# Cross-attention followed by a top-2 mixture-of-experts layer with a shared expert

A Trainium2 kernel in raw Bass, and a series of changes to it. Each change is traced through the code, then its result is given.

The kernel runs layer norm, masked cross-attention over `NB` = 8 batches, a second layer norm, a shared expert and routed experts, each engine in its own function of one block, with its own instruction stream. `v_proj` fills the 512 columns of `A` from `slice(H, 2 * H)`, so `H` is 512, `C` is 4, and the heads form `R` = 4 groups. In attention TensorE writes scores, transposes and products into eight PSUM banks, VectorE masks, normalises and adds residuals, ScalarE takes exponentials and copies results out, and GpSimd computes `rstd`. Full-precision products are made from high and low float32r parts in three passes. Counting semaphores alone order the engines, most waits in attention naming the number of increments that the batch and head group need.

## The inputs

The reference program's inputs, by name, type and shape:

~~~text
x: float32 [8, 112, 512]
ctx_512: float32 [8, 375, 128]
L0_xattn_Wq: float32 [512, 512]
L0_xattn_Wkv_expand: float32 [1024, 128]
L0_xattn_Wout: float32 [512, 512]
L0_ffn_gate_weight: float32 [8, 512]
L0_ffn_gate_up_weights: float32 [8, 704, 512]
L0_ffn_down_weights: float32 [8, 512, 352]
L0_ffn_shared_gate_up: float32 [1408, 512]
L0_ffn_shared_down: float32 [512, 704]
~~~

## The kernel

This version passes the check below. Parts that the changes do not touch are left out, as marked.

~~~python
import numpy as np
import concourse.bass as bass
from concourse import mybir
from concourse.alu_op_type import AluOpType as ALU
ACT = mybir.ActivationFunctionType
F32 = mybir.dt.float32
U32 = mybir.dt.uint32
I32 = mybir.dt.int32
F32R = mybir.dt.float32r
AX = mybir.AxisListType
P = 128
LN_EPS = 1e-5
MASKED = -3.0e38
class SbufMap:
    def __init__(self, nc):
        self.nc = nc
        self.at = -(-nc.sbuf_base // 32) * 32
    def region(self, nbytes):
        start, self.at = self.at, self.at + -(-nbytes // 32) * 32
        assert self.at <= self.nc.sbuf_usable_end, self.at
        return start
    def tensor(self, name, shape, dtype=F32):
        return self.inside([self.region(4 * int(np.prod(shape[1:]))), None], name, shape, dtype)
    def inside(self, cursor, name, shape, dtype=F32):
        nbytes = -(-4 * int(np.prod(shape[1:])) // 32) * 32
        t = self.nc.alloc_sbuf_tensor_at(name, shape, dtype, offset=cursor[0])
        cursor[0] += nbytes
        assert cursor[1] is None or cursor[0] <= cursor[1], name
        return t
def build(nc, x, ctxT, wqT, wkvT, woT, gateT, guT, dnT, sguT, sdnT, out):
    NB, SQ, H = x.shape
    L = ctxT.shape[0]
    C = H // P
    HD = 32
    NH = H // HD
    R = P // HD
    E = guT.shape[0]
    F = dnT.shape[1]
    FS = sdnT.shape[0]
    T = NB * SQ
    TOPK = 2
    NT = (TOPK * T + E * (P - 1)) // P
    FK = [(k, min(P, F - k)) for k in range(0, F, P)]
    FSK = [(k, min(P, FS - k)) for k in range(0, FS, P)]
    NJ = len(FSK)
    SCALE = float(np.float32(1.0) / np.sqrt(np.float32(HD)))
    assert L == P and NT == 21 and NB == 8 and R == 4
    m = SbufMap(nc)
    GU, DN = C * 2 * F, len(FK) * H
# ... lines 50 to 58 left out
    def loaded_and_split(cursor, name, shape):
        at = cursor[0]
        raw = m.inside(cursor, name, shape)
        lo = nc.alloc_sbuf_tensor_at(name + "_lo", shape, F32R, offset=at)
        return raw, (m.inside(cursor, name + "_hi", shape, F32R), lo)
    w_gate, w_gate2 = loaded_and_split(small, "w_gate", [P, C, E])
    BLK = 4
    NBLK = NB // BLK
    W = BLK * SQ
# ... lines 68 to 121 left out
    rowsum = sb("rowsum", [SQ, R, C])
    rrow = sb("rrow", [SQ, R, C])
    bn1, mv1, var1, rstd1 = (sb(n, [SQ, NB, k]) for n, k in (("bn1", 6), ("mv1", 2), ("var1", 1), ("rstd1", 1)))
    bn2, mv2, var2, rstd2 = (sb(n, [SQ, NB, k]) for n, k in (("bn2", 6), ("mv2", 2), ("var2", 1), ("rstd2", 1)))
    minus_half = sb("minus_half", [SQ, 1])
    sb = lambda name, shape, dtype=F32: m.inside(keep, name, shape, dtype)
# ... lines 128 to 150 left out
    eid_f = sb("eid_f", [1, NT])
    eid = m.inside(small, "eid", [1, NT], I32)
    bank = [nc.alloc_psum_tensor(f"bank{i}", [P, 512], F32) for i in range(8)]
    S = bank[0:4]
    A, B, CC, D = bank[4:8]
    xs_dram = nc.dram_tensor("xs_dram", [NT * P, H], F32, kind="Internal")
    ys_dram = nc.dram_tensor("ys_dram", [NT * P, H], F32, kind="Internal")
    names = (
        "x0 xrest wq wkv wo wgate ctx wsg0 wsg1 wsd0 wsd1 we we_late "
        "const zt sel zero "
        "ctx_hi ctx_lo wkv_hi wkv_lo wq_hi wq_lo wo_hi wo_lo wg_hi wg_lo wsg_hi wsg_lo wsd_hi wsd_lo "
        "bs1 st1 rs1a rs1b xn T1 xnT_hi xnT_lo Q QT K KT V Vs "
        "S ms mask exp rr prob PT probT O oT_hi oT_lo "
        "op x1 bs2 st2 rs2a rs2b x2n T2 x2T_hi x2T_lo "
        "lgT lgs lg rt rtc lexp trip rank pos scat "
        "sg ssil sact sact_hi sact_lo sdn sres "
        "pad pad_act xin Tx xs_hi xs_lo gu_hi gu_lo dn_hi dn_hi2 dn_lo dn_lo2 eg esil eact Ta aT_hi aT_lo edn ey yst fin out").split()
    s = {n: nc.alloc_semaphore(f"s_{n}") for n in names}
    s_gat = [nc.alloc_semaphore(f"s_gat{b}") for b in range(NB)]
    def chunked(b, n=H):
        return b[0:SQ, 0:n]
    def wait_alone(eng, sem, value):
        eng.wait_ge(sem, value)
        eng.nop(nofuse=True)
    with nc.Block() as block:
        @block.sync
        def _(sp):
# ... lines 178 to 184 left out
            def load_sg(j):
                k, w = FSK[j]
                for n in range(2):
                    sp.dma_start(w_sg[j % 2][:, :, n * w:(n + 1) * w], sguT[:, :, n * FS + k:n * FS + k + w])\
                        .then_inc(s[f"wsg{j % 2}"], 16)
            def load_sd(j):
                k, w = FSK[j]
                sp.dma_start(w_sd[j % 2][0:w, :], sdnT[k:k + w, :]).then_inc(s[f"wsd{j % 2}"], 16)
            for j in range(2):
# ... lines 194 to 196 left out
            sp.dma_start(xs_dram[:, :].rearrange("(n p) d -> p n d", p=P),
                         zeros[:, :].unsqueeze(1).to_broadcast([P, NT, H])).then_inc(s["zero"], 16)
            def load_gu(e, sem):
                sp.dma_start(w_gu[:, e * GU:(e + 1) * GU], guT[e].rearrange("p c f -> p (c f)")).then_inc(sem, 16)
            def load_dn(e, sem):
                k2 = F // P * P
                at = w_dn[:, e * DN:(e + 1) * DN].rearrange("p (k d) -> p k d", d=H)
                sp.dma_start(at[:, 0:k2 // P, :],
                             dnT[e, 0:k2, :].rearrange("(k p) d -> p k d", p=P)).then_inc(sem, 16)
                sp.dma_start(at[0:F - k2, k2 // P, :], dnT[e, k2:F, :]).then_inc(sem, 16)
            sp.wait_ge(s["op"], NB)
            def next_sg(j):
                sp.wait_ge(s["sg"], NBLK * (j - 1))
                load_sg(j)
            def next_sd(j):
                sp.wait_ge(s["sdn"], NB * (j - 1))
                load_sd(j)
# ... lines 214 to 232 left out
            next_sd(5)
            sp.wait_ge(s["sg"], NBLK * NJ)
            for e in range(E - n_late, E):
                load_dn(e, s["we_late"])
            def load_x(i):
                sp.dma_start(xs_in[:, :], xs_dram[bass.ds(i * P, P), :]).then_inc(s["xin"], 16)
            def store_y(i):
                sp.dma_start(ys_dram[bass.ds(i * P, P), :], y_sb[:, :]).then_inc(s["yst"], 16)
# ... lines 241 to 257 left out
        def _(pool):
            cnt = [0]
            def own(ins):
                cnt[0] += 1
                ins.then_inc(s["sel"], 1)
                pool.wait_ge(s["sel"], cnt[0])
            own(pool.memset(ident[:, :], 0.0))
            pool.affine_select(out=ident[:, :], in_=ident[:, :], compare_op=ALU.not_equal, fill=1.0, base=0,
                               pattern=[[-1, P]], channel_multiplier=1).then_inc(s["const"], 1)
            pool.memset(minus_half[:, :], -0.5).then_inc(s["const"], 1)
            pool.memset(zeros[:, :], 0.0).then_inc(s["zt"], 1)
            own(pool.memset(mask[:, :, :], 0.0))
            pool.affine_select(out=mask[:, :, :], in_=mask[:, :, :], compare_op=ALU.is_ge, fill=MASKED, base=0,
                               pattern=[[0, C], [-1, SQ]], channel_multiplier=1).then_inc(s["const"], 1)
            pool.wait_ge(s["const"], 3)
            def rstd(n, stats, var, rs, mv, own_sem, done):
                pool.wait_ge(s[stats], n + 1)
                pool.tensor_scalar(var[:, n, :], mv[:, n, 1:2], LN_EPS, 1.0, ALU.add, ALU.mult).then_inc(s[own_sem], 1)
                pool.wait_ge(s[own_sem], n + 1)
                pool.tensor_tensor(rs[:, n, :], var[:, n, :], minus_half[:, :], ALU.pow).then_inc(s[done], 1)
            for n in range(NB):
                rstd(n, "st1", var1, rstd1, mv1, "rs1a", "rs1b")
            pool.wait_ge(s["wo"], 16)
            pool.tensor_copy(w_o2[0][:, :, :], w_o[:, :, :]).then_inc(s["wo_hi"], 1)
            pool.wait_ge(s["wo_hi"], 1)
            pool.tensor_tensor(w_o2[1][:, :, :], w_o[:, :, :], w_o2[0][:, :, :].bitcast(F32), ALU.subtract)\
                .then_inc(s["wo_lo"], 1)
            own(pool.memset(tri[:, :], 1.0))
            own(pool.affine_select(out=tri[:, :], in_=tri[:, :], compare_op=ALU.is_gt, fill=0.0, base=0,
                                   pattern=[[1, SQ]], channel_multiplier=-1))
            own(pool.memset(ones[:, :], 1.0))
            own(pool.iota(down8[:, :, :], [[0, NB], [-1, E]], base=E, channel_multiplier=0,
                          allow_small_or_imprecise_dtypes=True))
            own(pool.memset(below[:, :, :], 1.0))
            own(pool.affine_select(out=below[:, :, :], in_=below[:, :, :], compare_op=ALU.is_gt, fill=0.0, base=0,
                                   pattern=[[1, E], [-1, E]], channel_multiplier=0))
            own(pool.iota(thresh[:, :, :], [[0, E], [P, T // P]], base=0, channel_multiplier=0,
                          allow_small_or_imprecise_dtypes=True))
            own(pool.iota(tile_no[:, :, :], [[1, NT], [0, E]], base=0, channel_multiplier=0,
                          allow_small_or_imprecise_dtypes=True))
            pool.memset(before[:, 0:1, :], 0.0).then_inc(s["const"], 1)
            for n in range(NB):
                rstd(n, "st2", var2, rstd2, mv2, "rs2a", "rs2b")
            pool.wait_ge(s["zero"], 16)
            pool.wait_ge(s["x2n"], NB)
            pool.wait_ge(s["pos"], 2)
            for b in range(NB):
                for k in range(TOPK):
                    pool.indirect_dma_start(
                        out=xs_dram[:, :], out_offset=bass.IndirectOffsetOnAxis(ap=slot_i[:, k, b:b + 1], axis=0),
                        in_=x2n[:, b, :], in_offset=None).then_inc(s["scat"], 16)
            def dn_parts(i, first=False):
                e = pool.value_load(eid[0:1, bass.ds(i, 1)], min_val=0, max_val=E - 1)
                w = FK[-1][1]
# ... lines 312 to 340 left out
        def _(pe):
            def transposes(dst, src):
                for c in range(C):
                    ins = pe.transpose(dst[:, c * SQ:(c + 1) * SQ], src[:, c * P:(c + 1) * P], ident[0:SQ, 0:SQ])
                return ins
            def product(dst, terms, start=True, stop=True):
                passes = [(a[i], b[j]) for a, b in terms for i, j in ((1, 0), (0, 1), (0, 0))]
                for n, (a, b) in enumerate(passes):
                    ins = pe.matmul(dst, a, b, start=start and n == 0, stop=stop and n == len(passes) - 1)
                return ins
            def both(pair, *at):
                return tuple(t[at] for t in pair)
            every = slice(None)
            def t1(n, bank_):
                pe.wait_ge(s["xn"], n + 1)
                transposes(bank_, xn[n % 2]).then_inc(s["T1"], 1)
            def q_proj(k, j, bank_):
                product(bank_[:, 0:W], [(both(w_q2, every, c, slice(j * P, (j + 1) * P)), both(xnT, every, c, every))
                                        for c in range(C)]).then_inc(s["Q"], 1)
            def k_proj(k, j, bank_):
                product(bank_[:, 0:W], [(both(w_kv2, every, slice(j * P, (j + 1) * P)),
                                         both(ctx2, every, slice(k * BLK, (k + 1) * BLK), every))]).then_inc(s["K"], 1)
            def v_proj(n):
                product(A[0:SQ, :], [(both(ctx2, every, n, every), both(w_kv2, every, slice(H, 2 * H)))])\
                    .then_inc(s["V"], 1)
            def out_proj(n, first, last):
                pe.wait_ge(s["oT_hi"], n + 1)
                pe.wait_ge(s["oT_lo"], n + 1)
                ins = product(D[0:SQ, :], [(both(oT, every, c, every), both(w_o2, every, c, every))
                                           for c in range(first, last)], first == 0, last == C)
                if last == C:
                    ins.then_inc(s["op"], 1)
            def t2(n):
                pe.wait_ge(s["x2n"], n + 1)
                for c in range(C):
                    ins = pe.transpose(B[:, c * SQ:(c + 1) * SQ], x2n[:, n, c * P:(c + 1) * P], ident[0:SQ, 0:SQ])
                ins.then_inc(s["T2"], 1)
            def scores(b):
                k, cols = b // BLK, slice(b % BLK * SQ, (b % BLK + 1) * SQ)
                pe.wait_ge(s["QT"], C * (k + 1))
                pe.wait_ge(s["KT"], C * (k + 1))
                for c in range(C):
                    for r in range(R):
                        rows = slice(HD * r, HD * (r + 1))
                        ins = pe.matmul(S[r][0:SQ, c * SQ:(c + 1) * SQ], qT[k][rows, c, cols], kT[k][rows, c, cols],
                                        start=True, stop=True)
                        if c == C - 1:
                            ins.then_inc(s["S"], 1)
            pe.wait_ge(s["const"], 3)
            for what in ("ctx_hi", "ctx_lo", "wkv_hi", "wkv_lo"):
                pe.wait_ge(s[what], 1)
            for j in range(C):
                k_proj(0, j, bank[4 + j])
            for n in range(BLK):
                t1(n, S[n])
            for what, value in (("wq_hi", 1), ("wq_lo", 1), ("xnT_hi", BLK), ("xnT_lo", BLK)):
                pe.wait_ge(s[what], value)
            for j in range(C):
                pe.wait_ge(s["KT"], j + 1)
                q_proj(0, j, bank[4 + j])
            scores(0)
            for n in range(BLK, NB):
                pe.wait_ge(s["QT"], n - BLK + 1)
                t1(n, bank[n])
            pe.wait_ge(s["xnT_hi"], BLK + 1)
            pe.wait_ge(s["xnT_lo"], BLK + 1)
            v_proj(0)
            pe.wait_ge(s["xnT_hi"], NB)
            pe.wait_ge(s["xnT_lo"], NB)
            def fill(j):
                q_proj(1, j, D)
                k_proj(1, j, CC)
            fill(0)
            for b in range(NB):
                if b + 1 < NB:
                    pe.wait_ge(s["mask"], R * (b + 1))
                    scores(b + 1)
                if 1 <= b + 1 < C:
                    pe.wait_ge(s["QT"], C + b + 1)
                    if b >= 2:
                        pe.wait_ge(s["x1"], b - 1)
                    pe.wait_ge(s["KT"], C + b + 1)
                    if b >= 1:
                        pe.wait_ge(s["oT_hi"], b)
                        pe.wait_ge(s["oT_lo"], b)
                    fill(b + 1)
                if b >= 2:
                    t2(b - 2)
                for r in range(R):
                    pe.wait_ge(s["prob"], R * b + r + 1)
                    if r == 0:
                        pe.wait_ge(s["Vs"], b + 1)
                    if r == 1 and b >= 2:
                        pe.wait_ge(s["x2T_hi"], b - 1)
                        pe.wait_ge(s["x2T_lo"], b - 1)
                    if r >= 2:
                        pe.wait_ge(s["probT"], R * b + r - 1)
                    for c in range(C):
                        ins = pe.transpose((A, B)[r % 2][0:SQ, c * SQ:(c + 1) * SQ], prob[r][:, c, :],
                                           ident[0:SQ, 0:SQ])
                    ins.then_inc(s["PT"], 1)
                    if b >= 1 and r == 1:
                        pe.wait_ge(s["QT"], C * NBLK if b >= C - 1 else C + b + 2)
                        if b >= 2:
                            pe.wait_ge(s["x1"], b - 1)
                        if b == 1:
                            pe.wait_ge(s["wo_hi"], 1)
                            pe.wait_ge(s["wo_lo"], 1)
                        out_proj(b - 1, 0, C // 2)
                    if b >= 1 and r == 3:
                        out_proj(b - 1, C // 2, C)
                pe.wait_ge(s["KT"], C * NBLK if b >= C - 1 else C + b + 2)
                for h in range(NH):
                    r, c = h % R, h // R
                    if c == 0:
                        pe.wait_ge(s["probT"], R * b + r + 1)
                    ins = pe.matmul(CC[HD * r:HD * (r + 1), c * SQ:(c + 1) * SQ], v_sb[:, h * HD:(h + 1) * HD],
                                    probT[r][:, c, :], start=True, stop=True)
                ins.then_inc(s["O"], 1)
                if b + 1 < NB:
                    v_proj(b + 1)
            t2(NB - 2)
            pe.wait_ge(s["x1"], NB - 1)
            out_proj(NB - 1, 0, C)
            def shared_gu(j, t):
                k, w = FSK[j]
                n = NBLK * j + t
                dst = (S[2 * t], S[2 * t + 1])
                if t == 0:
                    pe.wait_ge(s["wsg_hi"], j + 1)
                    pe.wait_ge(s["wsg_lo"], j + 1)
                if j >= 1:
                    pe.wait_ge(s["sact"], n - NBLK + 1)
                cols = slice(t * W, (t + 1) * W)
                for f0 in range(0, 2 * w, P):
                    ins = product(dst[f0 // P][:, 0:W], [(both(w_sg2[j % 2], every, c, slice(f0, f0 + P)),
                                                          both(x2T, every, c, cols)) for c in range(C)])
                ins.then_inc(s["sg"], 1)
            out_bank = (B, CC, D, A)
            def shared_down(j, t):
                k, w = FSK[j]
                pe.wait_ge(s["wsd_hi"], j + 1)
                pe.wait_ge(s["wsd_lo"], j + 1)
                pe.wait_ge(s["sact_hi"], NBLK * j + t + 1)
                pe.wait_ge(s["sact_lo"], NBLK * j + t + 1)
                for i in range(BLK):
                    n = NB * j + t * BLK + i
                    if n >= BLK:
                        pe.wait_ge(s["sres"], n - BLK + 1)
                    if n == BLK - 1:
                        pe.wait_ge(s["rt"], 1)
                    if n == NB + BLK - 1:
                        pe.wait_ge(s["pos"], 2)
                    product(out_bank[i][0:SQ, :], [(both(act_s2[t], slice(0, w), slice(i * SQ, (i + 1) * SQ)),
                                                    both(w_sd2[j % 2], slice(0, w), every))]).then_inc(s["sdn"], 1)
            def logits(t):
                product((CC, D)[t][0:E, 0:W], [(both(w_gate2, every, c, every), both(x2T, every, c, slice(t * W, (t + 1) * W)))
                                               for c in range(C)]).then_inc(s["lgT"], 1)
            pe.wait_ge(s["mask"], R * NB)
            shared_gu(0, 0)
            pe.wait_ge(s["x2T_hi"], NB - 1)
            pe.wait_ge(s["x2T_lo"], NB - 1)
            t2(NB - 1)
            pe.wait_ge(s["oT_lo"], NB)
            pe.wait_ge(s["wg_hi"], 1)
            pe.wait_ge(s["wg_lo"], 1)
            logits(0)
            pe.wait_ge(s["x2T_hi"], NB)
            pe.wait_ge(s["x2T_lo"], NB)
            shared_gu(0, 1)
            pe.wait_ge(s["x1"], NB)
            logits(1)
            shared_gu(1, 0)
            pe.wait_ge(s["lgs"], NBLK)
            for b in range(NB):
                ins = pe.transpose(A[0:SQ, b * E:(b + 1) * E], lgT[:, b * SQ:(b + 1) * SQ], ident[0:E, 0:E])
            ins.then_inc(s["lg"], 1)
            shared_down(0, 0)
            shared_gu(1, 1)
            shared_down(0, 1)
            shared_gu(2, 0)
            pe.wait_ge(s["trip"], 1)
            pe.wait_ge(s["sres"], NB)
# ... lines 524 to 527 left out
            shared_down(1, 0)
            shared_gu(2, 1)
            shared_down(1, 1)
            for j in range(3, NJ):
                shared_gu(j, 0)
                shared_down(j - 1, 0)
                shared_gu(j, 1)
                shared_down(j - 1, 1)
            shared_down(NJ - 1, 0)
            shared_down(NJ - 1, 1)
            def gate_up(i):
                pe.wait_ge(s["xs_hi"], i + 1)
                pe.wait_ge(s["xs_lo"], i + 1)
                for c in range(C):
                    pe.wait_ge(s["gu_hi"], C * i + c + 1)
                    pe.wait_ge(s["gu_lo"], C * i + c + 1)
                    for n, (x_, w_) in enumerate(((0, 1), (0, 0), (1, 0))):
                        for dst, f0 in ((S[0], 0), (S[1], F)):
                            ins = pe.matmul(dst[:, 0:F], xsT[x_][:, c, :], gu2[w_][:, c, f0:f0 + F],
                                            start=c == 0 and n == 0, stop=c == C - 1 and n == 2)
                    ins.then_inc(s["eg"], 1)
            def t_x(i):
                pe.wait_ge(s["xin"], 16 * i + 16)
                for c in range(C):
                    ins = pe.transpose(S[2][:, c * P:(c + 1) * P], xs_in[:, c * P:(c + 1) * P], ident[:, :])
                ins.then_inc(s["Tx"], 1)
            def down(i):
                pe.wait_ge(s["aT_hi"], i + 1)
                pe.wait_ge(s["aT_lo"], i + 1)
                for j in range(len(FK)):
                    if j == 0:
                        pe.wait_ge(s["dn_hi"], 2 * (i + 1))
                        pe.wait_ge(s["dn_lo"], i + 1)
                    else:
                        pe.wait_ge(s["dn_lo2"], 2 * (i + 1))
                    product(A[:, :], [(both(actT_e, every, j, every), both(dn2, every, j, every))],
                            j == 0, j == len(FK) - 1).then_inc(s["edn"], 1)
            def t_act(i):
                pe.wait_ge(s["eact"], i + 1)
                for j in range(len(FK)):
                    ins = pe.transpose(S[3][:, j * P:(j + 1) * P], act_e[:, j * P:(j + 1) * P], ident[:, :])
                ins.then_inc(s["Ta"], 1)
            t_x(0)
            gate_up(0)
# ... lines 572 to 593 left out
        def _(act):
            def copy_out(dst, src, sem):
                act.activation(dst, src, ACT.Copy).then_inc(s[sem], 1)
            def as_chunks(b, w=SQ, p=P):
                return b[0:p, 0:C * w].rearrange("p (c q) -> p c q", c=C)
            def hi(dst, src, sem):
                copy_out(dst, src, sem)
            def put_xnT(n, bank_):
                act.wait_ge(s["T1"], n + 1)
                at = n % BLK * SQ
                hi(xnT[0][:, :, at:at + SQ], as_chunks(bank_), "xnT_hi")
            def put_qT(k, j, bank_):
                act.wait_ge(s["Q"], C * k + j + 1)
                copy_out(qT[k][:, j, :], bank_[:, 0:W], "QT")
            def put_kT(k, j, bank_):
                act.wait_ge(s["K"], C * k + j + 1)
                copy_out(kT[k][:, j, :], bank_[:, 0:W], "KT")
            def put_v(n):
                act.wait_ge(s["V"], n + 1)
                copy_out(v_sb[:, :], A[0:SQ, :], "Vs")
            def put_x2T(n):
                act.wait_ge(s["T2"], n + 1)
                hi(x2T[0][:, :, n * SQ:(n + 1) * SQ], as_chunks(B), "x2T_hi")
            def sg_hi(j):
                act.wait_ge(s[f"wsg{j % 2}"], 32 * (j // 2 + 1))
                w2 = 2 * FSK[j][1]
                hi(w_sg2[j % 2][0][:, :, 0:w2], w_sg[j % 2][:, :, 0:w2], "wsg_hi")
            def sd_hi(j):
                act.wait_ge(s[f"wsd{j % 2}"], 16 * (j // 2 + 1))
                w = FSK[j][1]
                hi(w_sd2[j % 2][0][0:w, :], w_sd[j % 2][0:w, :], "wsd_hi")
            def exps(b, r):
                act.wait_ge(s["mask"], R * b + r + 1)
                if b >= 1:
                    act.wait_ge(s["PT"], R * (b - 1) + r + 1)
                for c in range(C):
                    ins = act.activation(prob[r][:, c, :], score[r][:, c, :], ACT.Exp, bias=negmax[:, r, c:c + 1],
                                         accum_out=rowsum[:, r, c:c + 1])
                ins.then_inc(s["exp"], 1)
            def put_pT(b, r):
                act.wait_ge(s["PT"], R * b + r + 1)
                copy_out(probT[r][:, :, :], as_chunks((A, B)[r % 2], p=SQ), "probT")
            act.wait_ge(s["ctx"], 16)
            hi(ctx2[0][:, :, :], ctx[:, :, :], "ctx_hi")
# ... lines 638 to 647 left out
            for n in range(BLK, NB):
                put_xnT(n, bank[n])
                exps(0, n - BLK)
            put_v(0)
            put_qT(1, 0, D)
            put_kT(1, 0, CC)
            for b in range(NB):
                if 1 <= b + 1 < C:
                    put_qT(1, b + 1, D)
                    put_kT(1, b + 1, CC)
                if b >= 2:
                    put_x2T(b - 2)
                if b < 2:
                    sg_hi(b)
                    sd_hi(b)
                if b == 2:
                    act.wait_ge(s["wgate"], 16)
                    hi(w_gate2[0][:, :, :], w_gate[:, :, :], "wg_hi")
                for r in range(0, R, 2):
                    put_pT(b, r)
                    put_pT(b, r + 1)
                    if b + 1 < NB:
                        exps(b + 1, r // 2)
                act.wait_ge(s["O"], b + 1)
                hi(oT[0][:, :, :], as_chunks(CC), "oT_hi")
                if b + 1 < NB:
                    put_v(b + 1)
                    exps(b + 1, 2)
                    exps(b + 1, 3)
            def shared_silu(j, t):
                w = FSK[j][1]
                act.wait_ge(s["sg"], NBLK * j + t + 1)
                act.activation(silu_s[t][0:w, :], S[2 * t][0:w, 0:W], ACT.Silu).then_inc(s["ssil"], 1)
            def shared_hi(j, t):
                w = FSK[j][1]
                n = NBLK * j + t
                if j >= 1:
                    act.wait_ge(s["sdn"], NB * (j - 1) + BLK * (t + 1))
                act.wait_ge(s["sact"], n + 1)
                hi(act_s2[t][0][0:w, :], act_s[t][0:w, :], "sact_hi")
            def put_logits(t):
                act.wait_ge(s["lgT"], t + 1)
                copy_out(lgT[:, t * W:(t + 1) * W], (CC, D)[t][0:E, 0:W], "lgs")
# ... lines 691 to 716 left out
            def xs_hi(i):
                act.wait_ge(s["Tx"], i + 1)
                hi(xsT[0][:, :, :], as_chunks(S[2], w=P), "xs_hi")
            def expert(i):
                return act.value_load(eid[0:1, bass.ds(i, 1)], min_val=0, max_val=E - 1)
            def gu_hi(e, i, c, first=False):
                if not first:
                    act.wait_ge(s["eg"], C * (i - 1) + c + 1)
                hi(gu2[0][:, c, :], w_gu[:, bass.ds(e * GU + c * 2 * F, 2 * F)], "gu_hi")
            def dn_hi(e, i, first=False):
                for j in range(2):
                    if not first:
                        act.wait_ge(s["edn"], len(FK) * (i - 1) + j + 1)
                    hi(dn2[0][:, j, :], w_dn[:, bass.ds(e * DN + j * H, H)], "dn_hi")
            def silu(i):
                act.wait_ge(s["eg"], C * (i + 1))
                act.activation(silu_e[:, :], S[0][:, 0:F], ACT.Silu).then_inc(s["esil"], 1)
            def put_y(i, wait=True):
                act.wait_ge(s["edn"], len(FK) * (i + 1))
                if wait:
                    act.wait_ge(s["yst"], 16 * i)
                copy_out(y_sb[:, :], A[:, :], "ey")
            def aT_hi(i):
                act.wait_ge(s["Ta"], i + 1)
                hi(actT_e[0][:, :, :], S[3][:, 0:len(FK) * P].rearrange("p (k t) -> p k t", t=P), "aT_hi")
            def step(i, first=False, second=False):
                e, e_next = expert(i), expert(i + 1)
                for c in range(C - 1):
                    gu_hi(e_next, i + 1, c)
                silu(i)
                xs_hi(i + 1)
                gu_hi(e_next, i + 1, C - 1)
                dn_hi(e, i, first=first)
                if not first:
                    put_y(i - 1, wait=not second)
                aT_hi(i)
# ... lines 753 to 769 left out
        def _(dve):
            def stats(n, bn, mv, own_sem, done):
                dve.bn_stats(bn[:, n, :], xres[:, n, :]).then_inc(s[own_sem], 1)
                dve.wait_ge(s[own_sem], n + 1)
                dve.bn_aggr(mv[:, n, :], bn[:, n, :]).then_inc(s[done], 1)
            def apply(n, dst, mv, rs, ready, done):
                dve.wait_ge(s[ready], n + 1)
                dve.tensor_scalar(dst, xres[:, n, :], mv[:, n, 0:1], rs[:, n, :],
                                  ALU.subtract, ALU.mult).then_inc(s[done], 1)
            def lo(parts, src, hi_sem, value, sem, at):
                dve.wait_ge(s[hi_sem], value)
                hi_, lo_ = (t[at] for t in parts)
                dve.tensor_tensor(lo_, src, hi_.bitcast(F32), ALU.subtract).then_inc(s[sem], 1)
            def as_chunks(b, w=SQ):
                return b[:, 0:C * w].rearrange("p (c q) -> p c q", c=C)
            def stats1(n):
                stats(n, bn1, mv1, "bs1", "st1")
            def apply1(n):
                if n >= 2:
                    dve.wait_ge(s["T1"], n - 1)
                apply(n, xn[n % 2][:, :], mv1, rstd1, "rs1b", "xn")
            def xnT_lo(n, bank_):
                at = n % BLK * SQ
                lo(xnT, as_chunks(bank_), "xnT_hi", n + 1, "xnT_lo", (slice(None), slice(None), slice(at, at + SQ)))
            def add_attention(n):
                dve.wait_ge(s["op"], n + 1)
                dve.tensor_tensor(xres[:, n, :], xres[:, n, :], D[0:SQ, :], ALU.add).then_inc(s["x1"], 1)
                dve.wait_ge(s["x1"], n + 1)
                stats(n, bn2, mv2, "bs2", "st2")
            def apply2(n):
                apply(n, x2n[:, n, :], mv2, rstd2, "rs2b", "x2n")
            def x2T_lo(n):
                lo(x2T, as_chunks(B), "x2T_hi", n + 1, "x2T_lo", (slice(None), slice(None), slice(n * SQ, (n + 1) * SQ)))
            def sg_lo(j):
                at = (slice(None), slice(None), slice(0, 2 * FSK[j][1]))
                lo(w_sg2[j % 2], w_sg[j % 2][at], "wsg_hi", j + 1, "wsg_lo", at)
            def sd_lo(j):
                at = (slice(0, FSK[j][1]), slice(None))
                lo(w_sd2[j % 2], w_sd[j % 2][at], "wsd_hi", j + 1, "wsd_lo", at)
            def masked(b, r):
                dve.wait_ge(s["S"], R * b + r + 1)
                dve.scalar_tensor_tensor(out=score[r][:, :, :].rearrange("p c k -> p (c k)"),
                                         in0=S[r][0:SQ, 0:C * SQ], scalar=SCALE,
                                         in1=mask[:, :, :].rearrange("p c k -> p (c k)"),
                                         op0=ALU.mult, op1=ALU.add).then_inc(s["ms"], 1)
                dve.wait_ge(s["ms"], R * b + r + 1)
                dve.tensor_reduce(negmax[:, r, :], score[r][:, :, :], AX.X, ALU.max, negate=True)\
                   .then_inc(s["mask"], 1)
            def normalised(b, r):
                dve.wait_ge(s["exp"], R * b + r + 1)
                dve.reciprocal(rrow[:, r, :], rowsum[:, r, :]).then_inc(s["rr"], 1)
                dve.wait_ge(s["rr"], R * b + r + 1)
                dve.tensor_tensor(prob[r][:, :, :], prob[r][:, :, :],
                                  rrow[:, r, :].unsqueeze(2).to_broadcast([SQ, C, SQ]), ALU.mult)\
                   .then_inc(s["prob"], 1)
            whole = slice(None)
            dve.wait_ge(s["x0"], 16)
            stats1(0)
            dve.wait_ge(s["ctx"], 16)
            lo(ctx2, ctx[:, :, :], "ctx_hi", 1, "ctx_lo", (whole, whole, whole))
            apply1(0)
            dve.wait_ge(s["wkv"], 16)
            lo(w_kv2, w_kv[:, :], "wkv_hi", 1, "wkv_lo", (whole, whole))
            dve.wait_ge(s["xrest"], 16)
# ... lines 834 to 851 left out
            masked(0, 1)
            xnT_lo(BLK, bank[BLK])
            apply1(BLK + 2)
            masked(0, 2)
            xnT_lo(BLK + 1, bank[BLK + 1])
            apply1(BLK + 3)
            masked(0, 3)
            for n in range(BLK + 2, NB):
                xnT_lo(n, bank[n])
            for r in range(R):
                normalised(0, r)
            for b in range(NB):
                if b + 1 < NB:
                    for r in range(R):
                        masked(b + 1, r)
                if b >= 2:
                    x2T_lo(b - 2)
                if b < 2:
                    sg_lo(b)
                    sd_lo(b)
                if b == 2:
                    lo(w_gate2, w_gate[:, :, :], "wg_hi", 1, "wg_lo", (whole, whole, whole))
                if b >= 1:
                    add_attention(b - 1)
                if b + 1 < NB:
                    normalised(b + 1, 0)
                    normalised(b + 1, 1)
                if b >= 1:
                    apply2(b - 1)
                lo(oT, as_chunks(CC), "oT_hi", b + 1, "oT_lo", (whole, whole, whole))
                if b + 1 < NB:
                    normalised(b + 1, 2)
                    normalised(b + 1, 3)
            add_attention(NB - 1)
            x2T_lo(NB - 2)
            apply2(NB - 1)
            def shared_act(j, t):
                k, w = FSK[j]
                n = NBLK * j + t
                dve.wait_ge(s["ssil"], n + 1)
                if j >= 1:
                    dve.wait_ge(s["sdn"], NB * (j - 1) + BLK * (t + 1))
                up = S[2 * t + 1][0:w, 0:W] if 2 * w > P else S[2 * t][w:2 * w, 0:W]
                dve.tensor_tensor(act_s[t][0:w, :], up, silu_s[t][0:w, :], ALU.mult).then_inc(s["sact"], 1)
                lo(act_s2[t], act_s[t][0:w, :], "sact_hi", n + 1, "sact_lo", (slice(0, w), whole))
            def add_shared(j, t):
                for i in range(BLK):
                    b = t * BLK + i
                    dve.wait_ge(s["sdn"], NB * j + b + 1)
                    dve.tensor_tensor(xres[:, b, :], xres[:, b, :], (B, CC, D, A)[i][0:SQ, :], ALU.add)\
                       .then_inc(s["sres"], 1)
            cnt = [0]
            def link(ins):
                cnt[0] += 1
                ins.then_inc(s["rtc"], 1)
                dve.wait_ge(s["rtc"], cnt[0])
            def over_e(v):
                return v.unsqueeze(2).to_broadcast([SQ, NB, E])
            def pick(p, top, first, oh):
                link(dve.tensor_reduce(top, p[:, :, :], AX.X, ALU.max))
                link(dve.tensor_tensor(eq[:, :, :], p[:, :, :], over_e(top), ALU.is_equal))
                link(dve.tensor_tensor(cand[:, :, :], eq[:, :, :], down8[:, :, :], ALU.mult))
                link(dve.tensor_reduce(first[:, :], cand[:, :, :], AX.X, ALU.max))
                link(dve.tensor_tensor(oh[:, :, :], down8[:, :, :], over_e(first[:, :]), ALU.is_equal))
# ... lines 916 to 974 left out
            def xs_lo(i):
                lo(xsT, as_chunks(S[2], P), "xs_hi", i + 1, "xs_lo", (whole, whole, whole))
            def expert(i):
                return dve.value_load(eid[0:1, bass.ds(i, 1)], min_val=0, max_val=E - 1)
            def gu_lo(e, i, c):
                lo(gu2, w_gu[:, bass.ds(e * GU + c * 2 * F, 2 * F)], "gu_hi", C * i + c + 1, "gu_lo", (whole, c, whole))
            def dn_lo(e, i):
                lo(dn2, w_dn[:, bass.ds(e * DN, H)], "dn_hi", 2 * i + 1, "dn_lo", (whole, 0, whole))
            def expert_act(i):
                dve.wait_ge(s["esil"], i + 1)
                dve.tensor_tensor(act_e[:, 0:F], S[1][:, 0:F], silu_e[:, :], ALU.mult).then_inc(s["eact"], 1)
            def aT_lo(i):
                lo(actT_e, S[3][:, 0:len(FK) * P].rearrange("p (k t) -> p k t", t=P), "aT_hi", i + 1, "aT_lo",
                   (whole, whole, whole))
            def step_e(i):
                e, e_next = expert(i), expert(i + 1)
                for c in range(C - 1):
                    gu_lo(e_next, i + 1, c)
                expert_act(i)
                xs_lo(i + 1)
                gu_lo(e_next, i + 1, C - 1)
                dn_lo(e, i)
                aT_lo(i)
# ... lines 998 to 1007 left out
            for b in range(NB):
# ... lines 1009 to 1011 left out
                dve.scalar_tensor_tensor(out=xres[:, b, :], in0=y_tok[:, b, 1, :], scalar=topw[:, 1, b:b + 1],
                                         in1=xres[:, b, :], op0=ALU.mult, op1=ALU.add).then_inc(s["fin"], 1)
def kernel(x, ctx_512, L0_xattn_Wq, L0_xattn_Wkv_expand, L0_xattn_Wout, L0_ffn_gate_weight,
           L0_ffn_gate_up_weights, L0_ffn_down_weights, L0_ffn_shared_gate_up, L0_ffn_shared_down):
    import concourse.bacc as bacc
    from concourse.bass_utils import run_bass_kernel_spmd
    def by_rows(w):
        t = np.swapaxes(np.asarray(w), -1, -2)
        t = t.reshape(*t.shape[:-2], t.shape[-2] // P, P, t.shape[-1])
        return np.swapaxes(t, -3, -2)
# ... lines 1022 to 1035 left out
    args = [nc.dram_tensor(n, a.shape, F32, kind="ExternalInput").ap() for n, a in arrays.items()]
    out = nc.dram_tensor("out", x.shape, F32, kind="ExternalOutput").ap()
# ... lines 1038 to 1041 left out
~~~

## The check

Each version is built for the chip and then run in the instruction-level simulator with its race detector on. The run must end, and the outputs must be finite and agree with the reference within bounds. A version can fail by a data race (a PSUM bank conflict among them), a semaphore race, a deadlock, NaN or inf, wrong values, a read of memory that it has not written, or a refusal by the build. The simulator fills memory that was never written with NaN and refuses most reads of bytes that still belong to an earlier tile.

## Change 1, to the kernel above

~~~diff
--- before.py
+++ after.py
@@ -160,7 +160,7 @@
         "const zt sel zero "
         "ctx_hi ctx_lo wkv_hi wkv_lo wq_hi wq_lo wo_hi wo_lo wg_hi wg_lo wsg_hi wsg_lo wsd_hi wsd_lo "
         "bs1 st1 rs1a rs1b xn T1 xnT_hi xnT_lo Q QT K KT V Vs "
-        "S ms mask exp rr prob PT probT O oT_hi oT_lo "
+        "S ms mask exp rr prob prob3 PT probT O oT_hi oT_lo "
         "op x1 bs2 st2 rs2a rs2b x2n T2 x2T_hi x2T_lo "
         "lgT lgs lg rt rtc lexp trip rank pos scat "
         "sg ssil sact sact_hi sact_lo sdn sres "
@@ -270,6 +270,12 @@
             pool.affine_select(out=mask[:, :, :], in_=mask[:, :, :], compare_op=ALU.is_ge, fill=MASKED, base=0,
                                pattern=[[0, C], [-1, SQ]], channel_multiplier=1).then_inc(s["const"], 1)
             pool.wait_ge(s["const"], 3)
+            def normalised(b):
+                r = R - 1
+                pool.wait_ge(s["rr"], R * (b + 1))
+                pool.tensor_tensor(prob[r][:, :, :], prob[r][:, :, :],
+                                   rrow[:, r, :].unsqueeze(2).to_broadcast([SQ, C, SQ]), ALU.mult)\
+                    .then_inc(s["prob3"], 1)
             def rstd(n, stats, var, rs, mv, own_sem, done):
                 pool.wait_ge(s[stats], n + 1)
                 pool.tensor_scalar(var[:, n, :], mv[:, n, 1:2], LN_EPS, 1.0, ALU.add, ALU.mult).then_inc(s[own_sem], 1)
@@ -296,7 +302,12 @@
             own(pool.iota(tile_no[:, :, :], [[1, NT], [0, E]], base=0, channel_multiplier=0,
                           allow_small_or_imprecise_dtypes=True))
             pool.memset(before[:, 0:1, :], 0.0).then_inc(s["const"], 1)
-            for n in range(NB):
+            normalised(0)
+            for n in range(1, NB):
+                if n >= 2:
+                    rstd(n - 2, "st2", var2, rstd2, mv2, "rs2a", "rs2b")
+                normalised(n)
+            for n in (NB - 2, NB - 1):
                 rstd(n, "st2", var2, rstd2, mv2, "rs2a", "rs2b")
             pool.wait_ge(s["zero"], 16)
             pool.wait_ge(s["x2n"], NB)
@@ -427,7 +438,20 @@
                 if b >= 2:
                     t2(b - 2)
                 for r in range(R):
-                    pe.wait_ge(s["prob"], R * b + r + 1)
+                    if r == 1 and b >= 1:
+                        pe.wait_ge(s["QT"], C * NBLK if b >= C - 1 else C + b + 2)
+                        if b >= 2:
+                            pe.wait_ge(s["x1"], b - 1)
+                        if b == 1:
+                            pe.wait_ge(s["wo_hi"], 1)
+                            pe.wait_ge(s["wo_lo"], 1)
+                        out_proj(b - 1, 0, 2)
+                    if r == 3 and b >= 1:
+                        out_proj(b - 1, 2, 3)
+                    if r < R - 1:
+                        pe.wait_ge(s["prob"], (R - 1) * b + r + 1)
+                    else:
+                        pe.wait_ge(s["prob3"], b + 1)
                     if r == 0:
                         pe.wait_ge(s["Vs"], b + 1)
                     if r == 1 and b >= 2:
@@ -439,16 +463,8 @@
                         ins = pe.transpose((A, B)[r % 2][0:SQ, c * SQ:(c + 1) * SQ], prob[r][:, c, :],
                                            ident[0:SQ, 0:SQ])
                     ins.then_inc(s["PT"], 1)
-                    if b >= 1 and r == 1:
-                        pe.wait_ge(s["QT"], C * NBLK if b >= C - 1 else C + b + 2)
-                        if b >= 2:
-                            pe.wait_ge(s["x1"], b - 1)
-                        if b == 1:
-                            pe.wait_ge(s["wo_hi"], 1)
-                            pe.wait_ge(s["wo_lo"], 1)
-                        out_proj(b - 1, 0, C // 2)
-                    if b >= 1 and r == 3:
-                        out_proj(b - 1, C // 2, C)
+                if b >= 1:
+                    out_proj(b - 1, 3, C)
                 pe.wait_ge(s["KT"], C * NBLK if b >= C - 1 else C + b + 2)
                 for h in range(NH):
                     r, c = h % R, h // R
@@ -818,6 +834,8 @@
             def normalised(b, r):
                 dve.wait_ge(s["exp"], R * b + r + 1)
                 dve.reciprocal(rrow[:, r, :], rowsum[:, r, :]).then_inc(s["rr"], 1)
+                if r == R - 1:
+                    return
                 dve.wait_ge(s["rr"], R * b + r + 1)
                 dve.tensor_tensor(prob[r][:, :, :], prob[r][:, :, :],
                                   rrow[:, r, :].unsqueeze(2).to_broadcast([SQ, C, SQ]), ALU.mult)\
~~~

The change moves the `prob[R - 1]` multiply from VectorE to GpSimd under a new semaphore `prob3`, and splits and moves the `out_proj` calls. Two things are to be checked: whether GpSimd's order of `rstd` and `normalised` leaves no circular wait with VectorE and TensorE, and whether each `prob` and `prob3` threshold in TensorE's loop matches the increments for that `b` and `r`.

GpSimd issues `normalised(0)`, `normalised(1)`, then `rstd(n - 2, ...)` before `normalised(n)` for n = 2 to 7, and `rstd` 6 and 7 last. In iteration b VectorE runs `add_attention(b - 1)`, which brings `st2` to b, then `apply2(b - 1)`, which needs `rs2b` >= b, and only later `normalised(b + 1, 3)`. The matching `rstd`, n = b - 1, stands behind GpSimd's `normalised(b)`, whose `rr` >= 4(b + 1) is supplied by VectorE's iteration b - 1. `add_attention(b - 1)` needs `op` >= b, so TensorE must pass `prob3` >= b + 1. That rests on the same `normalised(b)` and on `rstd` b - 2, fed in iteration b - 1. No wait leads back to itself.

VectorE raises `prob` for r = 0, 1, 2 only, so pair (b, r) brings it to 3b + r + 1, TensorE's threshold. GpSimd raises `prob3` once per b, to b + 1. `exps(b + 1, 3)` overwrites `prob[3]` after `PT` >= 4b + 4, a transpose behind that wait, and VectorE rewrites `rrow[:, 3, :]` only after that `exps`. The `out_proj` parts 0-1, 2 and 3 start once and raise `op` once.

Verdict: it passes the check.

Result: the version passed the check.

## Change 2, on top of change 1

~~~diff
--- before.py
+++ after.py
@@ -834,8 +834,6 @@
             def normalised(b, r):
                 dve.wait_ge(s["exp"], R * b + r + 1)
                 dve.reciprocal(rrow[:, r, :], rowsum[:, r, :]).then_inc(s["rr"], 1)
-                if r == R - 1:
-                    return
                 dve.wait_ge(s["rr"], R * b + r + 1)
                 dve.tensor_tensor(prob[r][:, :, :], prob[r][:, :, :],
                                   rrow[:, r, :].unsqueeze(2).to_broadcast([SQ, C, SQ]), ALU.mult)\
@@ -879,11 +877,13 @@
             for r in range(R):
                 normalised(0, r)
             for b in range(NB):
-                if b + 1 < NB:
-                    for r in range(R):
+                for r in range(R):
+                    if b + 1 < NB:
                         masked(b + 1, r)
-                if b >= 2:
-                    x2T_lo(b - 2)
+                    if b >= 3 and r == 0:
+                        x2T_lo(b - 2)
+                if b == 2:
+                    x2T_lo(0)
                 if b < 2:
                     sg_lo(b)
                     sd_lo(b)
~~~

The change drops the early return in VectorE's `normalised`, and issues `x2T_lo(b - 2)` after `masked(b + 1, 0)` from `b == 3` on. Two things are to be checked: whether `prob[R - 1]` is scaled by `rrow` exactly once with ordered accesses, and whether the `prob` increments per `b` match TensorE's threshold `(R - 1) * b + r + 1`.

VectorE's `normalised(b, 3)` writes the reciprocal and raises `rr` to 4(b + 1). Without the return it then waits for `rr` >= 4(b + 1), multiplies `prob[3]` in place and raises `prob`. GpSimd's `normalised(b)`, kept from the version it starts from, waits for the same `rr` >= 4(b + 1) and makes the same in-place multiply under `prob3`. At b = 0 both pass at `rr` = 4. GpSimd's `normalised` has no wait on `prob`, and VectorE's has none on `prob3`. GpSimd's read of `prob[3]` is therefore unordered against VectorE's write, and in either serial order the tile is scaled by `rrow` twice.

`prob` now rises four times per b, while TensorE counts three. At b = 0 the thresholds 1, 2 and 3 still fit. At b = 1, r = 0 the threshold is 4, which VectorE's multiply for (0, 3) supplies before `prob[0]` of the next batch is scaled. That second fault needs b = 1, so the unordered access to `prob[3]` at b = 0 is met first.

Verdict: it fails with a data race.

Result: the version failed with a data race.

~~~text
RaceCondition: Single-core race (core 0)
READ(prob3_106) without proper synchronization with prior op WRITE(prob3_106) which is DVE instruction #51, but this READ is only synchronized with DVE instructions through #50.
Prior Instruction I-3284 : DVE TensorTensor wait:S[s_rr]>=4 out=[dt.float32@prob3_106_set:[[448, 112], [1, 448]]] in=[dt.float32@prob3_106_set:[[448, 112], [1, 448]], dt.float32@rrow_131_set+12:[[16, 112], [1, 4], [0, 112]]] op=AluOpType.mult  update:S[s_prob]++1
Current Instruction I-365 :  PL TensorTensor wait:S[s_rr]>=4 out=[dt.float32@prob3_106_set:[[448, 112], [1, 448]]] in=[dt.float32@prob3_106_set:[[448, 112], [1, 448]], dt.float32@rrow_131_set+12:[[16, 112], [1, 4], [0, 112]]] op=AluOpType.mult  update:S[s_prob3]++1
~~~

## Change 3, on top of change 1

~~~diff
--- before.py
+++ after.py
@@ -397,6 +397,21 @@
                                         start=True, stop=True)
                         if c == C - 1:
                             ins.then_inc(s["S"], 1)
+            def shared_gu(j, t, halves=(0, 1)):
+                k, w = FSK[j]
+                n = NBLK * j + t
+                dst = (S[2 * t], S[2 * t + 1])
+                if t == 0 and halves[0] == 0:
+                    pe.wait_ge(s["wsg_hi"], j + 1)
+                    pe.wait_ge(s["wsg_lo"], j + 1)
+                if j >= 1:
+                    pe.wait_ge(s["sact"], n - NBLK + 1)
+                cols = slice(t * W, (t + 1) * W)
+                for h in halves[0:-(-2 * w // P)]:
+                    ins = product(dst[h][:, 0:W], [(both(w_sg2[j % 2], every, c, slice(h * P, (h + 1) * P)),
+                                                    both(x2T, every, c, cols)) for c in range(C)])
+                if halves[-1] == 1:
+                    ins.then_inc(s["sg"], 1)
             pe.wait_ge(s["const"], 3)
             for what in ("ctx_hi", "ctx_lo", "wkv_hi", "wkv_lo"):
                 pe.wait_ge(s[what], 1)
@@ -426,6 +441,11 @@
                 if b + 1 < NB:
                     pe.wait_ge(s["mask"], R * (b + 1))
                     scores(b + 1)
+                else:
+                    pe.wait_ge(s["mask"], R * NB)
+                    pe.wait_ge(s["x2T_hi"], BLK)
+                    pe.wait_ge(s["x2T_lo"], BLK)
+                    shared_gu(0, 0, (0,))
                 if 1 <= b + 1 < C:
                     pe.wait_ge(s["QT"], C + b + 1)
                     if b >= 2:
@@ -445,9 +465,7 @@
                         if b == 1:
                             pe.wait_ge(s["wo_hi"], 1)
                             pe.wait_ge(s["wo_lo"], 1)
-                        out_proj(b - 1, 0, 2)
-                    if r == 3 and b >= 1:
-                        out_proj(b - 1, 2, 3)
+                        out_proj(b - 1, 0, C - 1)
                     if r < R - 1:
                         pe.wait_ge(s["prob"], (R - 1) * b + r + 1)
                     else:
@@ -464,7 +482,7 @@
                                            ident[0:SQ, 0:SQ])
                     ins.then_inc(s["PT"], 1)
                 if b >= 1:
-                    out_proj(b - 1, 3, C)
+                    out_proj(b - 1, C - 1, C)
                 pe.wait_ge(s["KT"], C * NBLK if b >= C - 1 else C + b + 2)
                 for h in range(NH):
                     r, c = h % R, h // R
@@ -475,23 +493,10 @@
                 ins.then_inc(s["O"], 1)
                 if b + 1 < NB:
                     v_proj(b + 1)
+            shared_gu(0, 0, (1,))
             t2(NB - 2)
             pe.wait_ge(s["x1"], NB - 1)
             out_proj(NB - 1, 0, C)
-            def shared_gu(j, t):
-                k, w = FSK[j]
-                n = NBLK * j + t
-                dst = (S[2 * t], S[2 * t + 1])
-                if t == 0:
-                    pe.wait_ge(s["wsg_hi"], j + 1)
-                    pe.wait_ge(s["wsg_lo"], j + 1)
-                if j >= 1:
-                    pe.wait_ge(s["sact"], n - NBLK + 1)
-                cols = slice(t * W, (t + 1) * W)
-                for f0 in range(0, 2 * w, P):
-                    ins = product(dst[f0 // P][:, 0:W], [(both(w_sg2[j % 2], every, c, slice(f0, f0 + P)),
-                                                          both(x2T, every, c, cols)) for c in range(C)])
-                ins.then_inc(s["sg"], 1)
             out_bank = (B, CC, D, A)
             def shared_down(j, t):
                 k, w = FSK[j]
@@ -512,15 +517,13 @@
             def logits(t):
                 product((CC, D)[t][0:E, 0:W], [(both(w_gate2, every, c, every), both(x2T, every, c, slice(t * W, (t + 1) * W)))
                                                for c in range(C)]).then_inc(s["lgT"], 1)
-            pe.wait_ge(s["mask"], R * NB)
-            shared_gu(0, 0)
-            pe.wait_ge(s["x2T_hi"], NB - 1)
-            pe.wait_ge(s["x2T_lo"], NB - 1)
-            t2(NB - 1)
             pe.wait_ge(s["oT_lo"], NB)
             pe.wait_ge(s["wg_hi"], 1)
             pe.wait_ge(s["wg_lo"], 1)
             logits(0)
+            pe.wait_ge(s["x2T_hi"], NB - 1)
+            pe.wait_ge(s["x2T_lo"], NB - 1)
+            t2(NB - 1)
             pe.wait_ge(s["x2T_hi"], NB)
             pe.wait_ge(s["x2T_lo"], NB)
             shared_gu(0, 1)
@@ -679,11 +682,13 @@
                 if b == 2:
                     act.wait_ge(s["wgate"], 16)
                     hi(w_gate2[0][:, :, :], w_gate[:, :, :], "wg_hi")
-                for r in range(0, R, 2):
+                put_pT(b, 0)
+                if b + 1 < NB:
+                    exps(b + 1, 0)
+                for r in range(1, R):
                     put_pT(b, r)
-                    put_pT(b, r + 1)
-                    if b + 1 < NB:
-                        exps(b + 1, r // 2)
+                if b + 1 < NB:
+                    exps(b + 1, 1)
                 act.wait_ge(s["O"], b + 1)
                 hi(oT[0][:, :, :], as_chunks(CC), "oT_hi")
                 if b + 1 < NB:
@@ -879,11 +884,13 @@
             for r in range(R):
                 normalised(0, r)
             for b in range(NB):
-                if b + 1 < NB:
-                    for r in range(R):
+                for r in range(R):
+                    if b + 1 < NB:
                         masked(b + 1, r)
-                if b >= 2:
-                    x2T_lo(b - 2)
+                    if b >= 3 and r == 0:
+                        x2T_lo(b - 2)
+                if b == 2:
+                    x2T_lo(0)
                 if b < 2:
                     sg_lo(b)
                     sd_lo(b)
~~~

The change splits `shared_gu(0, 0)` into two halves issued earlier, moves `t2(NB - 1)` behind `logits(0)`, and reorders `out_proj`, `exps` and `x2T_lo`. Two things are to be checked: whether the waits before the first half cover every earlier read of `S[0]` and `S[1]` and the `x2T` columns used, and whether the new orders on TensorE, ScalarE and VectorE leave no circular wait.

The last score reads of `S[0]` and `S[1]` are in `masked(7, 0)` and `masked(7, 1)`, issued in VectorE's iteration 6. At b = 7 TensorE waits for `mask` >= 32, which `masked(7, 3)` supplies. Columns `slice(0, W)` of `x2T` hold n = 0 to 3, and both `x2T` waits ask for `BLK` = 4. `next_sd(5)` shows a sixth chunk, so w is 128 at j = 0. Half 0 fills `S[0]`, half 1 fills `S[1]` and alone raises `sg`. The Trainium skill's TensorE page has matmuls complete in program order, so that count covers both.

Those `x2T` counts come from iteration 5. `exps(b + 1, 0)` needs `masked(b + 1, 0)`, first in VectorE's iteration b, and `PT` >= 4b + 1. `exps(b + 1, 1)` follows `put_pT(b, 3)`, so its `PT` count is there. `x2T_lo(b - 2)` needs `t2(b - 2)`, issued before TensorE's `prob` waits. `logits(0)` waits for `oT_lo` >= 8, which `out_proj(7)` already required, and for gate weights split at b = 2, so `t2(7)` behind it gains no dependency.

Verdict: it passes the check.

Result: the version passed the check.

## Change 4, to the kernel above

~~~diff
--- before.py
+++ after.py
@@ -505,6 +505,9 @@
             pe.wait_ge(s["wg_hi"], 1)
             pe.wait_ge(s["wg_lo"], 1)
             logits(0)
+            pe.wait_ge(s["x2T_hi"], NB - 1)
+            pe.wait_ge(s["x2T_lo"], NB - 1)
+            t2(NB - 1)
             pe.wait_ge(s["x2T_hi"], NB)
             pe.wait_ge(s["x2T_lo"], NB)
             shared_gu(0, 1)
@@ -663,11 +666,13 @@
                 if b == 2:
                     act.wait_ge(s["wgate"], 16)
                     hi(w_gate2[0][:, :, :], w_gate[:, :, :], "wg_hi")
-                for r in range(0, R, 2):
+                put_pT(b, 0)
+                if b + 1 < NB:
+                    exps(b + 1, 0)
+                for r in range(1, R):
                     put_pT(b, r)
-                    put_pT(b, r + 1)
-                    if b + 1 < NB:
-                        exps(b + 1, r // 2)
+                if b + 1 < NB:
+                    exps(b + 1, 1)
                 act.wait_ge(s["O"], b + 1)
                 hi(oT[0][:, :, :], as_chunks(CC), "oT_hi")
                 if b + 1 < NB:
~~~

The change adds a `t2(NB - 1)` call after `logits(0)` and issues `exps(b + 1, 0)` at another point among the `put_pT` calls. Two things are to be checked: whether every write of `B` by `t2(NB - 1)` is ordered against the reads in `put_x2T` and `x2T_lo`, and whether each reordered `exps` wait can be met by work already issued.

The diff leaves the earlier `t2(NB - 1)`, behind `shared_gu(0, 0)`, in place, so `t2(7)` is issued twice. The first call raises `T2` to 8. `put_x2T(7)` waits for `T2` >= 8 and then reads `B`. The second call stands behind `logits(0)`. It waits for `x2T_hi` and `x2T_lo` >= 7, counts that TensorE required before the first call, and for `x2n` >= 8, already met too. The waits for 8 come only after it. Nothing orders the second write of `B` against ScalarE's read. The values are identical, but the Trainium skill's PSUM page counts two engines in one bank and quadrant as a collision, which can corrupt the read.

`exps(b + 1, 0)` needs `mask` >= 4(b + 1) + 1 from `masked(b + 1, 0)`, issued at the head of VectorE's iteration b, and `PT` >= 4b + 1, which `put_pT(b, 0)` has waited for. `exps(b + 1, 1)` needs `PT` >= 4b + 2 and follows `put_pT(b, 3)`, which waited for 4b + 4. These waits can be met, so what breaks is bank `B`.

Verdict: it fails with a data race.

Result: the version failed with a data race.

~~~text
PsumBankConflict: PSUM bank conflict (core 0): Activation READ(bank5) and the earlier PE WRITE(bank5) both use PSUM bank 5, partitions 0-31, and nothing orders them: the earlier instruction is PE instruction #728 and engine Activation is only synchronized with PE instructions through #712. Two engines may not access one 2048-byte PSUM bank within the same 32-partition quadrant at the same time, reads included and whether or not their bytes overlap (here partitions 0-127 on PE and 0-127 on Activation): the bank is one single-ported RAM per partition and the hardware does not arbitrate. On trn2 the NEFF runs to completion and NRT reports TRAINIUM_NC_ERROR_TYPE_PSUM_COLLISION (NRT_EXEC_COMPLETED_WITH_ERR, code 1004), a colliding read can return corrupted data and a colliding Activation or DVE write is mostly dropped; measured for every pairing of a PE write, an Activation read or write and a DVE read or write in one block, clean across quadrants and across banks. Order the two with a semaphore wait, or put them on different banks. (neuron-cc's scheduler fences such pairs, in a pass concourse does not run; Tile serializes the accesses to each PSUM bank.)
[cut]
~~~
